# A change to a kernel

A Trainium2 kernel in raw Bass. Each change is traced through the code before it is run; then its result is given, and at the end why.

## The inputs

From the reference program:

~~~python
kernel_name = 'mk_seq_preln_d2_jaxref_r4_4d40c8'
~~~

The reference program's inputs, by name, type and shape:

~~~text
L0_attn_x: float32 [8, 512, 256]
L0_attn_wq: float32 [256, 256]
L0_attn_bq: float32 [256]
L0_attn_wk: float32 [256, 256]
L0_attn_bk: float32 [256]
L0_attn_wv: float32 [256, 256]
L0_attn_bv: float32 [256]
L0_attn_wo: float32 [256, 256]
L0_attn_bo: float32 [256]
L0_attn_cos: float32 [800, 16]
L0_attn_sin: float32 [800, 16]
L0_ffn_router_weight: float32 [256, 8]
L0_ffn_w1: float32 [8, 256, 704]
L0_ffn_w2: float32 [8, 352, 256]
L1_attn_ln_g: float32 [256]
L1_attn_ln_b: float32 [256]
L1_attn_W_in: float32 [1024, 256]
L1_attn_conv_w: float32 [512, 1, 4]
L1_attn_conv_b: float32 [512]
L1_attn_W_x: float32 [48, 512]
L1_attn_W_dt: float32 [512, 16]
L1_attn_b_dt: float32 [512]
L1_attn_A_log: float32 [512, 16]
L1_attn_Dp: float32 [512]
L1_attn_W_out: float32 [256, 512]
L1_ffn_gate_W: float32 [256, 8]
L1_ffn_gate_b: float32 [8]
L1_ffn_expert_W: float32 [8, 256, 256]
L1_ffn_expert_b: float32 [8, 256]
~~~

## The kernel

This version passes the check below. Parts that the changes do not touch are left out, as marked.

~~~python
from contextlib import ExitStack
import numpy as np
import concourse.bass as bass
from concourse import mybir
ALU = mybir.AluOpType
ACT = mybir.ActivationFunctionType
AX = mybir.AxisListType
F32 = mybir.dt.float32
F32R = mybir.dt.float32r
P = 128
D = 256
NB, T = 8, 512
NT = NB * T // P
NH = 16
DK = D // NH
NJ = D // DK
SCALE = DK ** -0.5
HEADS = (0, 2, 1, 3)
def wait(eng, sem, value):
    if not isinstance(value, int) or value > 0:
        eng.wait_ge(sem, value)
def attention_phase(nc, all_sems, A, x_out):
    with ExitStack() as ctx:
        sb = lambda name, shape, dt=F32: ctx.enter_context(nc.sbuf_tensor("at_" + name, shape, dt))
        sem = lambda name: all_sems("at_" + name)
        x_in = A["x"]
        ident = sb("ident", [P, P])
        cosb, sinb, signb = (sb(n, [P, D]) for n in ("cosb", "sinb", "signb"))
        cols = sb("cols", [P, 11])
        bqk = sb("bqk", [P, 4])
        wraw = sb("wraw", [P, 2, 2, D])
        wrot = sb("wrot", [P, 2, D])
        w_hi = sb("w_hi", [P, 2, 2, D], F32R)
        w_lo = sb("w_lo", [P, 2, 2, D], F32R)
# ... lines 35 to 38 left out
        eps = sb("eps", [P, 1])
        xin = sb("xin", [P, 4, D])
        stats = sb("stats", [P, 6])
# ... lines 42 to 53 stand in the diff
        mx = sb("mx", [P, 2, 16])
        nm = sb("nm", [4, 512])
        nm_parts = sb("nm_parts", [4, 2, 512], F32R)
        probs = sb("probs", [P, 4, 4, 512])
        oc = sb("oc", [P, 512])
        sums = sb("sums", [P, 512])
# ... lines 60 to 66 stand in the diff
        o_ps = ctx.enter_context(nc.psum_tensor("at_o_ps", [P, 512], F32))
        f_ps = ctx.enter_context(nc.psum_tensor("at_f_ps", [P, 512], F32))
        w_in, wprep, const_set = sem("w_in"), sem("wprep"), sem("const_set")
        x_loaded = [sem(f"x_loaded{r}") for r in range(4)]
        stats_done, aggr_done = sem("stats_done"), sem("aggr_done")
        ln_done, rsq_done = sem("ln_done"), sem("rsq_done")
        pool_chain = sem("pool_chain")
# ... lines 74 to 80 stand in the diff
        mT_ready, nm_made, nm_hi_ready, nm_ready, nm_stored, nm_rows = (sem(n) for n in ("mT_ready", "nm_made", "nm_hi_ready", "nm_ready", "nm_stored", "nm_rows"))
# ... lines 82 to 90 stand in the diff
                first = [(ident, A["ident"]), (cosb, A["cosb"]), (sinb, A["sinb"]), (signb, A["signb"]),
                         (cols, A["at_cols"]), (wv, A["wvT"].rearrange("(k c) e -> c k e", k=2)),
                         (bvt, A["bvt"]), (wo, A["wo_pad"]), (bo, A["bo_rep"])]
                for dst, src in first:
                    sp.dma_start(dst[tuple(slice(None) for _ in dst.shape)], src).then_inc(w_in, 16)
                for m in range(2):
                    if m:
                        sp.wait_ge(wprep, 5)
                    for v, n in enumerate((("wqT", "wqTs"), ("wkT", "wkTs"))[m]):
                        sp.dma_start(wraw[:, v, :, :], A[n].rearrange("(k c) e -> c k e", k=2)).then_inc(w_in, 16)
                def load_stack(u):
                    r, n = u % 4, u // 4
# ... lines 103 to 114 stand in the diff
                    wait(sp, nm_rows, 32 * (u - 3))
                    sp.dma_start(nscr[r].rearrange("s h (c n) -> c (s h) n", c=4),
                                 nm_parts[:, :, :].bitcast(F32).rearrange("c s (h n) -> c (s h) n", h=4)).then_inc(nm_stored, 16)
                    sp.wait_ge(nm_stored, 16 * (u + 1))
                    for half in range(2):
# ... lines 120 to 146 stand in the diff
                        n = t // 4
                        wait(sp, x_stored, 16 * (n - 1))
                        sp.dma_start(xo[:, n % 2, :, :], x_in[n * 4 * P:(n + 1) * 4 * P, :].rearrange("(k p) c -> p k c", p=P)).then_inc(xo_loaded, 16)
                sp.wait_ge(x_stored, 16 * NB)
            @block.gpsimd
            def _(pool):
                fills = [(eps[:, :], 1e-5), (vau[:, :, :, :, :], 1.0), (qst[:, :, :, :].bitcast(F32), 0.0)]
                fills += [(kst[a:a + 32, :, :, :].bitcast(F32), v) for a, v in ((0, 0.0), (32, 1.0), (64, 0.0), (96, 1.0))]
                for n, (dst, value) in enumerate(fills):
                    wait(pool, const_set, n)
                    pool.memset(dst, value).then_inc(const_set, 1)
                def chain(ins, count):
# ... lines 159 to 189 stand in the diff
                        chain(pool.tensor_tensor(a, y, y, ALU.mult), 5 * u + 1)
                        chain(pool.tensor_tensor(b, v, eps[:, :], ALU.add), 5 * u + 2)
                        chain(pool.tensor_tensor(a, a, b, ALU.mult), 5 * u + 3)
                        chain(pool.tensor_scalar(a, a, -0.5, 1.5, ALU.mult, ALU.add), 5 * u + 4)
                        chain(pool.tensor_tensor(y, y, a, ALU.mult), 5 * u + 5)
                    if t % 4 == 3 and tile(t) is not None:
                        n = t // 4
                        pool.wait_ge(xo_loaded, 16 * (n + 1))
                        bo_all = bo[:, :].unsqueeze(1).broadcast_to([P, 4, D])
                        pool.tensor_tensor(xo[:, n % 2, :, :], xo[:, n % 2, :, :], bo_all, ALU.add).then_inc(xo_biased, 1)
            @block.scalar
            def _(act):
# ... lines 202 to 208 left out
                for t in SLOTS:
                    for k in range(16):
                        if tile(t) is not None:
                            exp(t, k)
                        if k == 3 and (u := tile(t - 1)) is not None:
                            act.wait_ge(pv_done, 4 * u + 4)
                            wait(act, oT_ready, u)
                            act.activation(oc[:, :], o_ps[:, :], ACT.Copy).then_inc(oc_ready, 1)
                        if k == 5 and (u := tile(t + 1)) is not None:
                            act.wait_ge(mT_ready, u + 1)
                            wait(act, nm_ready, u)
                            act.activation(nm[:, :], f_ps[0:4, :], ACT.Copy, scale=-1.0).then_inc(nm_made, 1)
                        if k == 8 and (u := tile(t - 1)) is not None:
                            act.wait_ge(sums_ready, u + 1)
                            act.activation(rsum[:, 0, :], sums[:, :], ACT.Ln).then_inc(lsum_done, 1)
                        if k == 9 and (u := tile(t - 1)) is not None:
# ... lines 225 to 242 stand in the diff
                def link(ins):
                    done[0] += 1
                    ins.then_inc(wprep, 1)
                    dve.wait_ge(wprep, done[0])
                dve.wait_ge(w_in, 16 * 11)
                link(dve.tensor_tensor(sinb[:, :], sinb[:, :], signb[:, :], ALU.mult))
                for m in range(2):
                    if m:
                        dve.wait_ge(w_in, 16 * 13)
                    for kt in range(2):
                        link(dve.tensor_tensor(wraw[:, 1, kt, :], wraw[:, 1, kt, :], sinb[:, :], ALU.mult)) if kt == 0 else \
                            dve.tensor_tensor(wraw[:, 1, kt, :], wraw[:, 1, kt, :], sinb[:, :], ALU.mult).then_inc(wprep, 1)
                    done[0] += 1
                    cos2 = cosb[:, :].unsqueeze(1).broadcast_to([P, 2, D])
                    dve.wait_ge(wprep, done[0])
                    link(dve.tensor_tensor(wrot[:, :, :], wraw[:, 0, :, :], cos2, ALU.mult))
                    link(dve.tensor_tensor(wrot[:, :, :], wrot[:, :, :], wraw[:, 1, :, :], ALU.add))
                    link(dve.tensor_copy(w_hi[:, m, :, :], wrot[:, :, :]))
                    link(dve.tensor_tensor(w_lo[:, m, :, :], wrot[:, :, :], w_hi[:, m, :, :], ALU.subtract))
                link(dve.tensor_tensor(cols[:, 9:10], cols[:, 9:10], cols[:, 10:11], ALU.mult))
                link(dve.tensor_scalar(cols[:, 4:8], cols[:, 4:8], cols[:, 9:10], None, ALU.mult))
                link(dve.tensor_scalar(bqk[:, :], cols[:, 0:4], cols[:, 8:9], None, ALU.mult))
                link(dve.tensor_tensor(bqk[:, :], bqk[:, :], cols[:, 4:8], ALU.add))
# ... lines 266 to 275 left out
                for t in SLOTS:
                    ahead = tile(t + 2)
                    if (p := tile(t - 6)) is not None:
                        n, a = p // 4, p % 4
                        dve.wait_ge(xo_biased, n + 1)
# ... lines 281 to 293 stand in the diff
                    max_pair(ahead, 2)
                    if (u := tile(t - 1)) is not None:
# ... lines 296 to 313 stand in the diff
                        v_in = f_ps[:, 0:256].rearrange("p (h c d) -> p h c d", h=4, d=DK)
                        v_b = bvt[:, :].rearrange("p (c d) -> p c d", d=DK).unsqueeze(1).broadcast_to([P, 4, 4, DK])
                        dve.tensor_tensor(vau[:, u % 4, :, :, 0:DK], v_in, v_b, ALU.add).then_inc(v_ready, 1)
                    max_pair(ahead, 6)
                    max_pair(ahead, 7)
            @block.tensor
            def _(pe):
                pe.wait_ge(w_in, 16 * 13)
                pe.wait_ge(wprep, 17)
                pe.wait_ge(const_set, 7)
                def of_head(stack, r, h, rows, chunk=None):
                    half = slice(64 * (h // 2), 64 * (h // 2) + rows)
                    return stack[half, r, h % 2, :] if chunk is None else stack[half, r, h % 2, chunk * P:(chunk + 1) * P]
# ... lines 327 to 332 left out
                def scores(u, m):
                    if m == 0:
                        pe.wait_ge(stack_ready[u % 4], 192 * (u // 4 + 1))
# ... lines 336 to 340 left out
                def values(t, c):
                    pe.wait_ge(exp_done, 16 * t + 4 * c + 4)
                    if c == 0:
                        wait(pe, oc_ready, t)
                        pe.wait_ge(v_ready, t + 1)
# ... lines 346 to 348 left out
                def maxima_T(u):
                    pe.wait_ge(max_done, 8 * u + 8)
# ... lines 351 to 377 stand in the diff
                    pe.wait_ge(oT_ready, 4 * n + 4)
# ... lines 379 to 385 stand in the diff
                            scores_T(t, k)
                        if k % 2 and (u := tile(t + 2)) is not None:
                            scores(u, k // 2)
                        if k == 2 and (u := tile(t - 1)) is not None:
# ... lines 390 to 412 stand in the diff
    def begin(self, n):
        self.base, self.count = n * self.per_batch, 0
# ... lines 415 to 422 left out
def batch_slots(eng, slot):
    slot(-1, 1, (0, 0))
    slot(0, 0, (1, 1))
    with eng.Fori(0, (NB - 2) // 2) as i:
        slot(2 * i + 1, 1, (2 * i + 2, 0))
        slot(2 * i + 2, 0, (2 * i + 3, 1))
    slot(NB - 1, 1, None)
def dve_normalise(dve, steps, passed, x, xn, stats, mv, rs, eps, var_ready, rs_ready, xn_ready, n, part):
# ... lines 431 to 439 left out
    else:
# ... lines 441 to 443 left out
        steps(dve.tensor_scalar(b, v, eps, None, ALU.add))
        steps(dve.tensor_tensor(a, a, b, ALU.mult))
        steps(dve.tensor_scalar(a, a, -0.5, 1.5, ALU.mult, ALU.add))
        steps(dve.tensor_tensor(rs[:, 3, :], y, a, ALU.mult))
        for k in range(4):
            last = dve.tensor_scalar(xn[:, k, :], x[:, k, :], mv[:, k, 0:1], rs[:, 3, k:k + 1], ALU.subtract, ALU.mult)
        last.then_inc(xn_ready, 1)
def dve_top2(dve, steps, p, order, work, small, both=True):
    bc = lambda s: s.unsqueeze(2).broadcast_to([P, 4, 8])
    m, m1, c = work[:, 0], work[:, 1], work[:, 2]
    steps(dve.tensor_reduce(small[:, 0, :], p, AX.X, ALU.add))
# ... lines 455 to 457 left out
    for r, mask in enumerate((m, m1)):
# ... lines 459 to 463 left out
        if r == 0:
            left = work[:, 3]
            steps(dve.scalar_tensor_tensor(left, mask, -2.0, p, ALU.mult, ALU.add))
    if not both:
        return m, m1
    steps(dve.tensor_tensor(m, m, m1, ALU.add))
    return m
def moe_swiglu_phase(nc, sem, A, x_in, x_out):
    E, F = 8, 352
    FT = [(0, 128), (128, 128), (256, 96)]
    SLOTS = 2 * NT + E
    STRIDE = 6
    N_STEPS = 4 + 3 + 5 + 1 + 14 + 1
    with ExitStack() as ctx:
        sb = lambda name, shape, dt=F32: ctx.enter_context(nc.sbuf_tensor("m0_" + name, shape, dt))
        ident = sb("ident", [P, P])
# ... lines 480 to 484 left out
        steps_of = sb("steps_of", [P, NT])
        slot_no = sb("slot_no", [1, SLOTS])
        eps = sb("eps", [P, 1])
        x = sb("x", [P, 2, 4, D])
        xn = sb("xn", [P, 2, 4, D])
        stats, mv, rs = sb("stats", [P, 4, 6]), sb("mv", [P, 4, 2]), sb("rs", [P, 4, 4])
        xT = sb("xT", [P, 2, T])
        work, small = sb("work", [P, 4, 4, E]), sb("small", [P, 4, 4])
        route = sb("route", [P, 3, 4, E])
        both = sb("both", [P, 4, E])
        routes = sb("routes", [P, 5, NT, E])
        upto = sb("upto", [P, E, NT])
        cmp = sb("cmp", [P, E, NT])
        ends, starts, ntiles = (sb(q, [P, E]) for q in ("ends", "starts", "ntiles"))
        row = sb("row", [P, NT, E])
        scr2 = sb("scr2", [P, NT, E])
        pos_f, pos = sb("pos_f", [P, NT, 2]), sb("pos", [P, NT, 2], mybir.dt.int32)
        prob = sb("prob", [P, NT, 2])
        expert_f, expert = sb("expert_f", [1, SLOTS]), sb("expert", [1, SLOTS], mybir.dt.int32)
        lcmp = sb("lcmp", [1, SLOTS, E])
# ... lines 505 to 507 left out
        xs = xn
# ... lines 509 to 513 left out
        xs_d = nc.dram_tensor("m0_xs_list", (SLOTS * P, D), F32, kind="Internal").ap()
        o_d = nc.dram_tensor("m0_o_list", (SLOTS * P, D), F32, kind="Internal").ap()
        xn_d = nc.dram_tensor("m0_xn_rows", (NB * T, D), F32, kind="Internal").ap()
        y_ps = ctx.enter_context(nc.psum_tensor("m0_y_ps", [P, 2, 2, 512], F32))
        f_ps = ctx.enter_context(nc.psum_tensor("m0_f_ps", [P, 2, T], F32))
        o_ps = ctx.enter_context(nc.psum_tensor("m0_o_ps", [P, 512], F32))
        r_ps = ctx.enter_context(nc.psum_tensor("m0_r_ps", [P, 512], F32))
        names = """const_in w_hi w_ready steps var_ready ln_ready rs_ready xn_ready xn_stored xT_ps xT_ready logits z_ready
                   exp_ready both_ready ranks routed const_set zeroed gsteps expert_set idx_ready
                   xs_ps hi_ready lo_ready y_ready silu_ready g_ready gT_ps gT_hi_ready gT_lo_ready o_ready o_copied half x_done x_stored"""
        S = {q: sem("m0_" + q) for q in names.split()}
# ... lines 525 to 544 left out
        def batches(eng, slot):
            slot(0, 0)
            slot(1, 1)
            with eng.Fori(1, NB // 2) as i:
                slot(2 * i, 0)
                slot(2 * i + 1, 1)
        def ahead_batches(eng, slot):
            slot(0, 0)
            slot(1, 1)
            with eng.Fori(1, NB // 2 - 1) as i:
# ... lines 555 to 561 left out
        with nc.Block() as block:
            @block.sync
            def _(sp):
                sp.dma_start(x[:, 0, :, :], x_in[0:T, :].rearrange("(k p) c -> p k c", p=P)).then_inc(x_loaded[0], 16)
                for dst, src in ((ident[:, :], A["ident"]), (rw[:, :, :], A["m0_rw"]), (order[:, :, :], A["order"]), (tri[:, :, :], A["tri"]),
                                 (steps_of[:, :], A["steps_of"]), (slot_no[:, :], A["slot_no"])):
                    sp.dma_start(dst, src).then_inc(S["const_in"], 16)
                sp.dma_start(x[:, 1, :, :], x_in[T:2 * T, :].rearrange("(k p) c -> p k c", p=P)).then_inc(x_loaded[1], 16)
                def slot(n, b):
                    for j, (r, parts) in enumerate(pieces(n, b)):
                        wait(sp, S["w_ready"], 3 * n + j - 1)
                        for dst, src, _, _ in parts:
                            sp.dma_start(dst, src).then_inc(w_in[r], 16)
                    sp.wait_ge(S["xn_ready"], n + 1)
                    sp.dma_start(xn_d[bass.ds(n * T, T), :].rearrange("(k p) c -> p k c", p=P), xn[:, b, :, :]).then_inc(S["xn_stored"], 16)
# ... lines 577 to 586 left out
                sp.wait_ge(S["xn_stored"], 16 * NB)
                sp.wait_ge(S["zeroed"], 16 * (SLOTS // 4))
            @block.gpsimd
            def _(pool):
                pool.memset(eps[:, :], 1e-5).then_inc(S["const_set"], 1)
                pool.memset(rows_b[:, :, :], 0.0).then_inc(S["const_set"], 1)
                def slot(n, b):
                    for j, (r, parts) in enumerate(pieces(n, b)):
                        pool.wait_ge(S["w_hi"], 3 * n + j + 1)
# ... lines 596 to 600 left out
            def _(act):
                act.preload_act_table_set("natural_log_exp_and_others")
                act.wait_ge(S["const_set"], 1)
                def split(n, b, j):
                    r, parts = list(pieces(n, b))[j]
# ... lines 606 to 609 left out
                    last.then_inc(S["w_hi"], 1)
                def slot(n, b):
# ... lines 612 to 618 left out
                    act.activation(xT[:, :, :], f_ps[:, :, :], ACT.Copy).then_inc(S["xT_ready"], 1)
# ... lines 620 to 625 left out
            def _(dve):
                steps = Steps(dve, S["steps"], N_STEPS)
                dve.wait_ge(S["const_in"], 16 * 6)
                def slot(n, b):
# ... lines 630 to 642 left out
                    dve.tensor_tensor(route[:, 0, :, :], z_in, small[:, 0, :].unsqueeze(2).broadcast_to([P, 4, E]), ALU.subtract).then_inc(S["z_ready"], 1)
                    dve.wait_ge(S["exp_ready"], n + 1)
                    first, second = dve_top2(dve, steps, route[:, 0, :, :], order[:, :, :], work, small, both=False)
# ... lines 646 to 648 left out
                    dve.tensor_tensor(both[:, :, :], first, second, ALU.add).then_inc(S["both_ready"], 1)
# ... lines 650 to 658 left out
            def _(pe):
                pe.wait_ge(S["const_in"], 16 * 6)
                def slot(n, b):
# ... lines 662 to 667 left out
                    pe.wait_ge(S["xT_ready"], n + 1)
# ... lines 669 to 707 left out
        with nc.Block() as block:
            @block.sync
            def _(sp):
                def slot(n, b):
                    if not is_int(n) or n > 1:
                        sp.wait_ge(scattered[b], 8 * parity_count(n, b) - 128)
                    sp.dma_start(xn[:, b, :, :], xn_d[bass.ds(n * T, T), :].rearrange("(k p) c -> p k c", p=P)).then_inc(xs_loaded[b], 16)
# ... lines 715 to 724 left out
            def _(pool):
                def slot(n, b):
# ... lines 727 to 730 left out
                    for k in range(4):
                        for c in range(2):
                            pool.indirect_dma_start(xs_d, bass.IndirectOffsetOnAxis(ap=idx[:, b, k, c:c + 1], axis=0), xn[:, b, k, :], None).then_inc(scattered[b], 16)
                batches(pool, slot)
                for r in range(2):
                    pool.wait_ge(scattered[r], 64 * NB)
        with nc.Block() as block:
# ... lines 738 to 745 left out
            def tile(t, lag):
                t = t + lag
                return None if is_int(t) and not 0 <= t < SLOTS else t
# ... lines 749 to 755 left out
            def _(sp):
# ... lines 757 to 764 left out
                for r in range(2):
                    sp.wait_ge(o_stored[r], 16 * (SLOTS // 2))
            @block.scalar
            def _(act):
                def slot(t, r, k=None):
                    if (q := tile(t, 1)) is not None:
                        act.wait_ge(S["xs_ps"], q + 1)
                        wait(act, S["y_ready"], q - 1)
                        act.activation(xsT_hi[:, 1 - r, :, :], f_ps[:, 0, 0:2 * P].rearrange("p (k t) -> p k t", k=2), ACT.Copy).then_inc(S["hi_ready"], 1)
# ... lines 774 to 777 left out
                    if (q := tile(t, -1)) is not None:
# ... lines 779 to 781 left out
                        act.activation(gT_hi[0:96, 1 - r, 2, :], gT_in(2, 3), ACT.Copy).then_inc(S["gT_hi_ready"], 1)
                slots(act, slot)
            @block.vector
            def _(dve):
                def slot(t, r, k=None):
                    if (q := tile(t, 1)) is not None:
                        dve.wait_ge(S["hi_ready"], q + 1)
                        dve.tensor_tensor(xsT_lo[:, 1 - r, :, :], f_ps[:, 0, 0:2 * P].rearrange("p (k t) -> p k t", k=2), xsT_hi[:, 1 - r, :, :],
                                          ALU.subtract).then_inc(S["lo_ready"], 1)
# ... lines 791 to 793 left out
                    if (q := tile(t, -1)) is not None:
                        dve.wait_ge(S["gT_hi_ready"], q + 1)
                        dve.tensor_tensor(gT_lo[:, 1 - r, 0:2, :], gT_in(0, 2), gT_hi[:, 1 - r, 0:2, :], ALU.subtract)
                        dve.tensor_tensor(gT_lo[0:96, 1 - r, 2, :], gT_in(2, 3), gT_hi[0:96, 1 - r, 2, :], ALU.subtract).then_inc(S["gT_lo_ready"], 1)
# ... lines 798 to 804 left out
            def _(pe):
# ... lines 806 to 809 left out
                def slot(t, r, k=None):
# ... lines 811 to 819 left out
                    if (q := tile(t, 0)) is not None:
# ... lines 821 to 823 left out
                        for half in range(2):
                            parts = [(xt, w, kt) for kt in range(2) for xt, w in ((xsT_hi, w1_hi), (xsT_lo, w1_hi), (xsT_hi, w1_lo))]
# ... lines 826 to 835 left out
                    if (q := tile(t, -2)) is not None:
# ... lines 837 to 839 left out
                        parts = [(gg, w, f) for f in range(3) for gg, w in ((gT_hi, w2_hi), (gT_lo, w2_hi), (gT_hi, w2_lo))]
# ... lines 841 to 846 left out
        with nc.Block() as block:
            rows_in = [[xn[:, 0], xn[:, 1]], [xT[:, :, :].rearrange("p k (a c) -> p (k a) c", a=2), rows_b]]
            @block.sync
            def _(sp):
# ... lines 851 to 861 left out
                sp.wait_ge(S["x_stored"], 16 * NB)
            @block.gpsimd
            def _(pool):
                def slot(n, b):
                    pool.wait_ge(S["idx_ready"], NB + n + 1)
# ... lines 867 to 876 left out
            def _(dve):
# ... lines 878 to 884 left out
                def add(n, b):
                    dve.wait_ge(tiles_loaded[b], 16 * (SLOTS // 2) + parity_count(n, b))
                    dve.wait_ge(gathered[b], 8 * parity_count(n, b))
                    dve.wait_ge(S["idx_ready"], NB + n + 1)
                    for c in range(2):
                        for k in range(4):
                            ins = dve.scalar_tensor_tensor(x[:, b, k, :], rows_in[b][c][:, k, :], pr[:, b, k, c:c + 1], x[:, b, k, :], ALU.mult, ALU.add)
                        if c == 0:
                            ins.then_inc(S["half"], 1)
                            dve.wait_ge(S["half"], n + 1)
# ... lines 895 to 901 left out
def moe_linear_phase(nc, sem, A, x_in, x_out):
    E, PAIRS = 8, 4
    DVE_AT, ACT_AT, PE_AT, LOW_AT = (3, 5, 10, 11), (4, 9, 11, 15), (9, 11, 15), 10
    N_STEPS = 4 + 3 + 5 + 3 + 15 + 4
    with ExitStack() as ctx:
        sb = lambda name, shape, dt=F32: ctx.enter_context(nc.sbuf_tensor("m1_" + name, shape, dt))
        ident = sb("ident", [P, P])
        w_hi, w_lo = (sb(f"w_{s}", [P, PAIRS, 2, 2 * D], F32R) for s in ("hi", "lo"))
# ... lines 910 to 916 left out
        xn = sb("xn", [P, 4, D])
        stats, mv, rs = sb("stats", [P, 4, 6]), sb("mv", [P, 4, 2]), sb("rs", [P, 4, 4])
        xT = sb("xT", [P, 2, T])
        xT_hi, xT_lo = (sb(f"xT_{s}", [P, 2, 2, T], F32R) for s in ("hi", "lo"))
# ... lines 921 to 926 left out
        f_ps = ctx.enter_context(nc.psum_tensor("m1_f_ps", [P, 2, T], F32))
# ... lines 928 to 937 left out
        def low(pool, n, b):
            pool.wait_ge(xT_ready, n + 1)
            pool.wait_ge(xT_hi_ready, n + 1)
            if not isinstance(n, int) or n > 1:
                pool.wait_ge(o_ready, UNITS * (n - 1))
            pool.tensor_tensor(xT_lo[:, b, :, :], xT[:, :, :], xT_hi[:, b, :, :], ALU.subtract).then_inc(xT_lo_ready, 1)
        with nc.Block() as block:
            @block.sync
            def _(sp):
                sp.dma_start(x[:, 0, :, :], x_in[0:T, :].rearrange("(k p) c -> p k c", p=P)).then_inc(x_loaded[0], 16)
                for dst, src in ((ident[:, :], A["ident"]), (gw[:, :, :], A["m1_gw"]), (gb[:, :], A["m1_gb"]), (eb[:, :], A["m1_eb"]),
                                 (order[:, :, :], A["order"])):
                    sp.dma_start(dst, src).then_inc(const_in, 16)
# ... lines 951 to 966 left out
                sp.wait_ge(x_stored, 16 * NB)
            @block.gpsimd
            def _(pool):
                pool.memset(eps[:, :], 1e-5).then_inc(const_set, 1)
                low(pool, 0, 0)
                for e in range(PAIRS):
                    pool.wait_ge(w_hi_s, e + 1)
                    pool.tensor_tensor(w_lo[:, e, :, :], raw[:, e, :, :], w_hi[:, e, :, :], ALU.subtract).then_inc(w_ready, 1)
                def add_odd(n, b, u):
                    k, e = u // PAIRS, u % PAIRS
                    for j in (e - 1, e):
                        if j > 0:
# ... lines 979 to 981 left out
                            pool.tensor_tensor(odd[:, k, :], odd[:, k, :], odd_in[:, j - 1, :], ALU.add).then_inc(odd_added, 1)
                    if e == PAIRS - 1:
                        pool.wait_ge(odd_added, q + 1)
                        pool.wait_ge(acc_done, UNITS // 2 * n + 2 * (k + 1))
                        pool.tensor_tensor(x[:, b, k, :], x[:, b, k, :], odd[:, k, :], ALU.add).then_inc(tile_done, 1)
# ... lines 987 to 996 left out
            def _(act):
                act.preload_act_table_set("natural_log_exp_and_others")
                act.wait_ge(const_set, 1)
                def before(n, b, part):
# ... lines 1001 to 1006 left out
                    if part == 1:
                        act.wait_ge(xT_ps, n + 1)
                        wait(act, xT_lo_ready, n)
# ... lines 1010 to 1012 left out
                        act.activation(xT[:, :, :], f_ps[:, :, :], ACT.Copy).then_inc(xT_ready, 1)
                        act.activation(xT_hi[:, b, :, :], f_ps[:, :, :], ACT.Copy).then_inc(xT_hi_ready, 1)
# ... lines 1015 to 1017 left out
                    if part == 3:
# ... lines 1019 to 1021 left out
                        act.activation(combT[:, b, :], f_ps[0:E, 0, :], ACT.Copy).then_inc(combT_ready, 1)
# ... lines 1023 to 1035 left out
                def slot(n, b, following):
                    if isinstance(n, int) and n < 0:
                        for part in range(3):
                            before(0, 0, part)
                        for e in range(PAIRS):
                            if e == 0:
                                act.wait_ge(w_in, 16 * PAIRS)
                            act.activation(w_hi[:, e, :, :], raw[:, e, :, :], ACT.Copy).then_inc(w_hi_s, 1)
# ... lines 1044 to 1053 left out
            def _(dve):
                steps = Steps(dve, steps_s, N_STEPS)
                dve.wait_ge(const_in, 80)
                def before(n, b, part):
# ... lines 1058 to 1065 left out
                    if part == 2:
# ... lines 1067 to 1072 left out
                        dve.tensor_tensor(p[:, :, :], p[:, :, :], bc(small[:, 0, :]), ALU.subtract).then_inc(z_ready, 1)
# ... lines 1074 to 1084 left out
                def accumulate(n, b, u):
# ... lines 1086 to 1088 left out
                    if u % PAIRS == 0 and k % 2 == 0:
                        dve.wait_ge(b_ready, 2 * n + k // 2 + 1)
                        dve.tensor_tensor(x[:, b, k:k + 2, :], b_ps[:, k // 2, :].rearrange("p (a c) -> p a c", a=2), x[:, b, k:k + 2, :],
                                          ALU.add).then_inc(b_added, 1)
# ... lines 1093 to 1117 left out
            def _(pe):
                pe.wait_ge(const_in, 80)
                def before(n, b, part):
# ... lines 1121 to 1127 left out
                    if part == 1:
                        pe.wait_ge(xT_hi_ready, n + 1)
# ... lines 1130 to 1138 left out
                def slot(n, b, following):
# ... lines 1140 to 1143 left out
                    pe.wait_ge(xT_lo_ready, n + 1)
                    pe.wait_ge(combT_ready, n + 1)
                    for u in range(UNITS):
# ... lines 1147 to 1159 left out
                        parts = [(xt, w, kt) for kt in range(2) for xt, w in ((xT_hi, w_hi), (xT_lo, w_hi), (xT_hi, w_lo))]
# ... lines 1161 to 1167 left out
DS, DTR = 16, 16
ND = DI // P
# ... lines 1170 to 1182 left out
def mamba_phase(nc, sem, A, x_in, x_out):
    with ExitStack() as ctx:
        sb = lambda name, shape, dt=F32: ctx.enter_context(nc.sbuf_tensor("mb_" + name, shape, dt))
        ident = sb("ident", [P, P])
# ... lines 1187 to 1197 left out
        xn = sb("xn", [P, 4, D])
# ... lines 1199 to 1213 left out
        scr = nc.dram_tensor("mb_scr", (2, 2 * DS, T), F32, kind="Internal").ap()
# ... lines 1215 to 1217 left out
        f_ps = ctx.enter_context(nc.psum_tensor("mb_f_ps", [P, 2, T], F32))
# ... lines 1219 to 1222 left out
        S = {q: sem("mb_" + q) for q in names.split()}
# ... lines 1224 to 1235 left out
        def fill(n, kind, i):
# ... lines 1237 to 1241 left out
            if isinstance(n, int):
                parts = [before(m) for m in range(-1, n)] + [before(n, at)]
                return bank, sum(p[0] for p in parts), sum(p[1] for p in parts) + 1
            parts = [before(-1), before(0), before(1, at)]
# ... lines 1246 to 1253 left out
        def slots(eng, unit, run, lag=0, end=None):
            every = range(ND * NP)
            def slot(n, b, _):
                first = isinstance(n, int) and n < 0
# ... lines 1258 to 1279 left out
        with nc.Block() as block:
            @block.sync
            def _(sp):
# ... lines 1283 to 1286 left out
                for dst, src in ((ident[:, :], A["ident"]), (cols[:, :, 0:7], A["mb_cols"]), (lnc[:, :, :], A["mb_ln"]), (a_neg[:, :, :], A["mb_alog"]),
# ... lines 1288 to 1290 left out
                    sp.dma_start(dst, src).then_inc(S["const_in"], 16)
# ... lines 1292 to 1342 left out
            def _(act):
# ... lines 1344 to 1366 left out
                def run(kind, i, n, m, b):
                    if kind in ("z", "tr", "xi", "conv", "dt", "dt0"):
                        bank, used, ready = fill(n, kind, i)
# ... lines 1370 to 1427 left out
            def _(dve):
# ... lines 1429 to 1466 left out
                def run(kind, i, n, m, b):
                    if kind in ("out", "tr"):
                        bank, used, ready = fill(n, kind, i)
# ... lines 1470 to 1512 left out
            def _(pe):
# ... lines 1514 to 1531 left out
                def run(kind, i, n, m, b):
# ... lines 1533 to 1543 left out
                    bank, used, ready = fill(n, kind, i)
                    out = f_ps[:, bank, :]
                    wait(pe, f_used[bank], used)
                    if kind == "out":
                        pe.wait_ge(S["y_lo_ready"], ND * m + ND)
                        for a in range(2):
                            tok = slice((2 * i + a) * P, (2 * i + a + 1) * P)
                            parts = [(yy, w, d) for d in range(ND) for yy, w in ((y_hi, wo_hi), (y_lo, wo_hi), (y_hi, wo_lo))]
                            for c, (yy, w, d) in enumerate(parts):
                                last = pe.matmul(out[:, a * D:(a + 1) * D], yy[:, d, tok], w[:, d, :], start=(c == 0), stop=(c == 3 * ND - 1))
                    elif kind in ("xi", "z"):
# ... lines 1555 to 1558 left out
                        parts = [(w, h, kt) for kt in range(2) for w, h in ((wi_hi, hT_hi), (wi_lo, hT_hi), (wi_hi, hT_lo))]
# ... lines 1560 to 1581 left out
def four_phases(nc, A, x4):
    x1, x2, x3 = (nc.dram_tensor(f"x{i}", (NB * T, D), F32, kind="Internal").ap() for i in (1, 2, 3))
    passed = nc.alloc_semaphore(name="passed")
    phases = ((attention_phase, (x1,)), (moe_swiglu_phase, (x1, x2)), (mamba_phase, (x2, x3)), (moe_linear_phase, (x3, x4)))
    for phase, ends in phases:
        used = []
        def sem(name):
            if name == "passed":
                return passed
            used.append(nc.alloc_semaphore(name=name))
            return used[-1]
# ... lines 1593 to 1646 left out
~~~

## The check

Each version is built for the chip and then run in the instruction-level simulator with its race detector on. The run must end, and the outputs must be finite and agree with the reference within bounds. A version can fail by a data race, a semaphore race, a deadlock, NaN or inf, wrong values, a read of memory that it has not written, or a refusal by the build. The simulator fills memory that was never written with NaN and refuses most reads of bytes that still belong to an earlier tile.

## Change 1, to the kernel above

~~~diff
--- before.py
+++ after.py
@@ -42,12 +42,12 @@
         mv = sb("mv", [P, 4, 2])
         rs = sb("rs", [P, 4, 4])
         xn = sb("xn", [P, D])
-        xT = sb("xT", [P, 4, 2, P])
-        xT_hi = sb("xT_hi", [P, 2, P], F32R)
-        xT_lo = sb("xT_lo", [P, 2, P], F32R)
-        qk = sb("qk", [P, 4, P])
-        qk_hi = sb("qk_hi", [P, 4, P], F32R)
-        qk_lo = sb("qk_lo", [P, 4, P], F32R)
+        xT = sb("xT", [P, 4, 2, T])
+        xT_hi = sb("xT_hi", [P, 2, 2, T], F32R)
+        xT_lo = sb("xT_lo", [P, 2, 2, T], F32R)
+        qk = sb("qk", [P, 2, T])
+        qk_hi = sb("qk_hi", [P, 2, T], F32R)
+        qk_lo = sb("qk_lo", [P, 2, T], F32R)
         qst = sb("qst", [P, 4, 2, 512], F32R)
         kst = sb("kst", [P, 4, 2, 512], F32R)
         vau = sb("vau", [P, 4, 4, 4, 32])
@@ -60,7 +60,7 @@
         rsum = sb("rsum", [P, 2, 512])
         oT = sb("oT", [P, 2, 4, 512])
         xo = sb("xo", [P, 2, 4, D])
-        scr = nc.dram_tensor("at_scr", (4, 2, 2, DK, 4, NJ, 32), F32, kind="Internal").ap()
+        scr = nc.dram_tensor("at_scr", (2, 2, 2, DK, NH, NJ, 32), F32, kind="Internal").ap()
         nscr = nc.dram_tensor("at_nscr", (4, 2, 4, 512), F32, kind="Internal").ap()
         s_ps = ctx.enter_context(nc.psum_tensor("at_s_ps", [P, 2, 2, 512], F32))
         t_ps = ctx.enter_context(nc.psum_tensor("at_t_ps", [P, 2, 512], F32))
@@ -74,7 +74,7 @@
         xn_ready = sem("xn_ready")
         xT_ps_ready, xT_ready, xT_hi_ready, xT_lo_ready = (sem(n) for n in ("xT_ps_ready", "xT_ready", "xT_hi_ready", "xT_lo_ready"))
         qk_ps_ready, qk_ready, qk_hi_ready, qk_lo_ready = (sem(n) for n in ("qk_ps_ready", "qk_ready", "qk_hi_ready", "qk_lo_ready"))
-        scr_written = sem("scr_written")
+        scr_written = [[sem(f"scr_written{n}{b}") for b in range(2)] for n in range(2)]
         stack_ready = [sem(f"stack_ready{r}") for r in range(4)]
         v_ps_ready, v_ready = sem("v_ps_ready"), sem("v_ready")
         s_ready, max_done = sem("s_ready"), sem("max_done")
@@ -82,9 +82,12 @@
         t_ready, exp_done, pv_done = sem("t_ready"), sem("exp_done"), sem("pv_done")
         oc_ready, sums_ready, lsum_done, rsum_ready, oT_ready = (sem(n) for n in ("oc_ready", "sums_ready", "lsum_done", "rsum_ready", "oT_ready"))
         xo_loaded, xo_biased, wo_ready, xo_ready, x_stored = (sem(n) for n in ("xo_loaded", "xo_biased", "wo_ready", "xo_ready", "x_stored"))
-        SLOTS = range(-8, NT + 6)
+        SLOTS = range(-15, NT + 6)
         def tile(t):
             return t if 0 <= t < NT else None
+        def chunk(t):
+            q = t + 8
+            return q if 0 <= q < 4 * NB else None
         with nc.Block() as block:
             @block.sync
             def _(sp):
@@ -103,12 +106,13 @@
                     if u == 0:
                         sp.wait_ge(const_set, 7)
                     wait(sp, t_ready, 16 * (u - 3))
-                    sp.wait_ge(scr_written, 128 * (u + 1))
+                    for b in range(2):
+                        sp.wait_ge(scr_written[n % 2][b], 64 * (n // 2 + 1))
                     for kind, m, st, at in ((0, 0, qst, 0), (0, 0, qst, 32), (0, 1, kst, 0), (0, 1, kst, 16), (1, 0, qst, 16), (1, 1, kst, 32)):
                         for half in range(2):
                             row = 64 * half + at
                             sp.dma_start(st[row:row + 16, r, :, :].bitcast(F32).rearrange("d h n -> d (h n)"),
-                                         scr[r, kind, m, :, 2 * half:2 * half + 2].rearrange("d h j k -> d (h j k)")).then_inc(stack_ready[r], 16)
+                                         scr[n % 2, kind, m, :, 4 * r + 2 * half:4 * r + 2 * half + 2].rearrange("d h j k -> d (h j k)")).then_inc(stack_ready[r], 16)
                 def load_maxima(u):
                     r = u % 4
                     sp.wait_ge(nm_ready, u + 1)
@@ -120,27 +124,29 @@
                         at = 64 * half + 48
                         sp.dma_start(qst[at:at + 2, r, :, :].bitcast(F32).rearrange("s h n -> s (h n)"),
                                      nscr[r, :, 2 * half:2 * half + 2].rearrange("s h n -> s (h n)")).then_inc(nm_rows, 16)
-                def write_scratch(u):
-                    r, n = u % 4, u // 4
-                    wait(sp, stack_ready[r], 192 * n)
-                    for kind, src, ready in ((0, qk_hi, qk_hi_ready), (1, qk_lo, qk_lo_ready)):
-                        sp.wait_ge(ready, u + 1)
-                        for a in range(4):
-                            to = scr[r, kind, a // 2, :, :, 8 * (a % 2):8 * (a % 2) + 8, :].rearrange("d h j k -> j d h k")
-                            sp.dma_start(to, src[:, a, :].bitcast(F32)).then_inc(scr_written, 16)
+                def write_scratch(q):
+                    n, a = q // 4, q % 4
+                    if a == 0:
+                        for r in range(4):
+                            wait(sp, stack_ready[r], 192 * (n - 1))
+                    to = lambda kind: scr[n % 2, kind, a // 2, :, :, 8 * (a % 2):8 * (a % 2) + 8, :].rearrange("d h j k -> j d h k")
+                    sp.wait_ge(qk_hi_ready, q + 1)
+                    sp.dma_start(to(0), qk_hi[:, q % 2, :].bitcast(F32)).then_inc(scr_written[n % 2][a % 2], 16)
+                    sp.wait_ge(qk_lo_ready, q + 1)
+                    sp.dma_start(to(1), qk_lo[:, q % 2, :].bitcast(F32)).then_inc(scr_written[n % 2][a % 2], 16)
                 def store(n):
                     sp.wait_ge(xo_ready, 4 * (n + 1))
                     sp.dma_start(x_out[n * 4 * P:(n + 1) * 4 * P, :].rearrange("(k p) c -> p k c", p=P), xo[:, n % 2, :, :]).then_inc(x_stored, 16)
                 for t in SLOTS:
                     if (u := tile(t + 3)) is not None:
                         load_stack(u)
-                    if (u := tile(t + 8)) is not None:
+                    if (u := tile(t + 15)) is not None:
                         wait(sp, xn_ready, u - 3)
                         sp.dma_start(xin[:, u % 4, :], x_in[u * P:(u + 1) * P, :]).then_inc(x_loaded[u % 4], 16)
                     if (u := tile(t + 1)) is not None:
                         load_maxima(u)
-                    if (u := tile(t + 4)) is not None:
-                        write_scratch(u)
+                    if (q := chunk(t)) is not None:
+                        write_scratch(q)
                     if t % 4 == 1 and t >= 9:
                         store((t - 9) // 4)
                     if t % 4 == 2 and tile(t) is not None:
@@ -159,31 +165,33 @@
                     ins.then_inc(pool_chain, 1)
                     pool.wait_ge(pool_chain, count)
                 for t in SLOTS:
-                    if (u := tile(t + 4)) is not None:
+                    if (u := tile(t + 11)) is not None:
+                        n, cols_u = u // 4, slice((u % 4) * P, (u % 4 + 1) * P)
                         pool.wait_ge(xT_ready, u + 1)
-                        wait(pool, qk_ps_ready, u)
-                        pool.tensor_copy(xT_hi[:, :, :], xT[:, u % 4, :, :]).then_inc(xT_hi_ready, 1)
+                        wait(pool, qk_ps_ready, 4 * (n - 1))
+                        pool.tensor_copy(xT_hi[:, n % 2, :, cols_u], xT[:, n % 4, :, cols_u]).then_inc(xT_hi_ready, 1)
                         pool.wait_ge(xT_hi_ready, u + 1)
-                        pool.tensor_tensor(xT_lo[:, :, :], xT[:, u % 4, :, :], xT_hi[:, :, :], ALU.subtract).then_inc(xT_lo_ready, 1)
+                        pool.tensor_tensor(xT_lo[:, n % 2, :, cols_u], xT[:, n % 4, :, cols_u], xT_hi[:, n % 2, :, cols_u], ALU.subtract).then_inc(xT_lo_ready, 1)
                     if (u := tile(t + 1)) is not None:
                         pool.wait_ge(nm_made, u + 1)
                         wait(pool, nm_stored, 16 * u)
                         pool.tensor_copy(nm_parts[:, 0, :], nm[:, :]).then_inc(nm_hi_ready, 1)
                         pool.wait_ge(nm_hi_ready, u + 1)
                         pool.tensor_tensor(nm_parts[:, 1, :], nm[:, :], nm_parts[:, 0, :], ALU.subtract).then_inc(nm_ready, 1)
-                    if (u := tile(t + 4)) is not None:
-                        pool.wait_ge(qk_ready, u + 1)
-                        wait(pool, scr_written, 128 * u)
-                        pool.tensor_copy(qk_hi[:, :, :], qk[:, :, :]).then_inc(qk_hi_ready, 1)
-                        pool.wait_ge(qk_hi_ready, u + 1)
-                        pool.tensor_tensor(qk_lo[:, :, :], qk[:, :, :], qk_hi[:, :, :], ALU.subtract).then_inc(qk_lo_ready, 1)
+                    if (q := chunk(t)) is not None:
+                        b = q % 2
+                        pool.wait_ge(qk_ready, q + 1)
+                        wait(pool, scr_written[(q - 2) // 4 % 2][b], 64 * ((q - 2) // 8) + 32 * ((q - 2) % 4 // 2 + 1) if q > 1 else 0)
+                        pool.tensor_copy(qk_hi[:, b, :], qk[:, b, :]).then_inc(qk_hi_ready, 1)
+                        pool.wait_ge(qk_hi_ready, q + 1)
+                        pool.tensor_tensor(qk_lo[:, b, :], qk[:, b, :], qk_hi[:, b, :], ALU.subtract).then_inc(qk_lo_ready, 1)
                     if (u := tile(t - 1)) is not None:
                         n, r = u // 4, u % 4
                         pool.wait_ge(rsum_ready, u + 1)
                         wait(pool, wo_ready, 4 * (n - 1))
                         pool.tensor_tensor(oT[:, n % 2, r, :].rearrange("p (k j) -> p j k", j=NJ), oc[:, :].rearrange("p (j k) -> p j k", j=NJ),
                                            rsum[:, 1, :].rearrange("p (j k) -> p j k", j=NJ), ALU.mult).then_inc(oT_ready, 1)
-                    if (u := tile(t + 7)) is not None:
+                    if (u := tile(t + 14)) is not None:
                         p = u % 4
                         pool.wait_ge(rsq_done, u + 1)
                         y, v, a, b = rs[:, p, 1:2], mv[:, p, 1:2], rs[:, p, 2:3], rs[:, p, 3:4]
@@ -225,18 +233,13 @@
                             act.wait_ge(lsum_done, u + 1)
                             wait(act, oT_ready, u)
                             act.activation(rsum[:, 1, :], rsum[:, 0, :], ACT.Exp, scale=-1.0).then_inc(rsum_ready, 1)
-                        if k == 11 and (u := tile(t + 7)) is not None:
+                        if k == 11 and (u := tile(t + 14)) is not None:
                             act.wait_ge(aggr_done, u + 1)
                             wait(act, xn_ready, u - 3)
                             act.activation(rs[:, u % 4, 0:1], mv[:, u % 4, 1:2], ACT.Ln, bias=eps[:, :]).then_inc(ln_done, 1)
-                        if k == 12 and (u := tile(t + 7)) is not None:
+                        if k == 12 and (u := tile(t + 14)) is not None:
                             act.wait_ge(ln_done, u + 1)
                             act.activation(rs[:, u % 4, 1:2], rs[:, u % 4, 0:1], ACT.Exp, scale=-0.5).then_inc(rsq_done, 1)
-                        if k == 13 and (u := tile(t + 5)) is not None:
-                            act.wait_ge(xT_ps_ready, u + 1)
-                            wait(act, xT_lo_ready, u - 3)
-                            wait(act, v_ps_ready, u - 3)
-                            act.activation(xT[:, u % 4, :, :], f_ps[:, 0:2 * P].rearrange("p (k t) -> p k t", k=2), ACT.Copy).then_inc(xT_ready, 1)
             @block.vector
             def _(dve):
                 done = [0]
@@ -281,13 +284,13 @@
                         dve.wait_ge(wo_ready, p + 1)
                         dve.tensor_tensor(xo[:, n % 2, a, :], f_ps[:, 0:D], xo[:, n % 2, a, :], ALU.add).then_inc(xo_ready, 1)
                     max_pair(ahead, 0)
-                    if (u := tile(t + 5)) is not None:
+                    if (u := tile(t + 12)) is not None:
                         dve.wait_ge(pool_chain, 5 * u + 5)
                         wait(dve, xT_ps_ready, u)
                         dve.tensor_scalar(xn[:, :], xin[:, u % 4, :], mv[:, u % 4, 0:1], rs[:, u % 4, 1:2],
                                           ALU.subtract, ALU.mult).then_inc(xn_ready, 1)
                     max_pair(ahead, 1)
-                    if (u := tile(t + 7)) is not None:
+                    if (u := tile(t + 14)) is not None:
                         dve.wait_ge(x_loaded[u % 4], 16 * (u // 4 + 1))
                         wait(dve, aggr_done, u)
                         dve.bn_stats(stats[:, :], xin[:, u % 4, :]).then_inc(stats_done, 1)
@@ -296,18 +299,23 @@
                         dve.wait_ge(oc_ready, u + 1)
                         wait(dve, lsum_done, u)
                         dve.stream_shuffle(sums[:, :], oc[:, :], [16 + q % 16 for q in range(32)]).then_inc(sums_ready, 1)
-                    if (u := tile(t + 7)) is not None:
+                    if (u := tile(t + 14)) is not None:
                         dve.wait_ge(stats_done, u + 1)
                         wait(dve, xn_ready, u - 3)
                         dve.bn_aggr(mv[:, u % 4, :], stats[:, :]).then_inc(aggr_done, 1)
                     max_pair(ahead, 3)
-                    if (u := tile(t + 4)) is not None:
-                        dve.wait_ge(qk_ps_ready, u + 1)
-                        wait(dve, qk_lo_ready, u)
-                        b_all = bqk[:, :].unsqueeze(2).broadcast_to([P, 4, P])
-                        dve.tensor_tensor(qk[:, :, :], f_ps[:, :].rearrange("p (a t) -> p a t", a=4), b_all, ALU.add).then_inc(qk_ready, 1)
+                    if (q := chunk(t)) is not None:
+                        dve.wait_ge(qk_ps_ready, q + 1)
+                        wait(dve, qk_lo_ready, q - 1)
+                        dve.tensor_scalar(qk[:, q % 2, :], f_ps[:, :], bqk[:, q % 4:q % 4 + 1], None, ALU.add).then_inc(qk_ready, 1)
                     max_pair(ahead, 4)
                     max_pair(ahead, 5)
+                    if (u := tile(t + 12)) is not None:
+                        dve.wait_ge(xT_ps_ready, u + 1)
+                        wait(dve, xT_lo_ready, u - 15)
+                        wait(dve, v_ps_ready, u - 15)
+                        dve.tensor_copy(xT[:, u // 4 % 4, :, (u % 4) * P:(u % 4 + 1) * P],
+                                        f_ps[:, 2 * P:4 * P].rearrange("p (k t) -> p k t", k=2)).then_inc(xT_ready, 1)
                     if (u := tile(t + 2)) is not None:
                         dve.wait_ge(v_ps_ready, u + 1)
                         wait(dve, pv_done, 4 * (u - 3))
@@ -351,27 +359,26 @@
                     for h in range(4):
                         last = pe.transpose(f_ps[0:4, h * P:(h + 1) * P], mx[:, u % 2, 4 * h:4 * h + 4], ident[:, :])
                     last.then_inc(mT_ready, 1)
-                def queries_keys(u):
-                    pe.wait_ge(xT_lo_ready, u + 1)
-                    for a in range(4):
-                        m, et = a // 2, a % 2
-                        parts = [(wt, xt, kt) for kt in range(2) for wt, xt in ((w_hi, xT_hi), (w_lo, xT_hi), (w_hi, xT_lo))]
-                        for n3, (wt, xt, kt) in enumerate(parts):
-                            last = pe.matmul(f_ps[:, a * P:(a + 1) * P], wt[:, m, kt, et * P:(et + 1) * P], xt[:, kt, :],
-                                             start=(n3 == 0), stop=(n3 == 5))
+                def queries_keys(q):
+                    n, a = q // 4, q % 4
+                    m, et = a // 2, a % 2
+                    pe.wait_ge(xT_lo_ready, 4 * n + 4)
+                    parts = [(wt, xt, kt) for kt in range(2) for wt, xt in ((w_hi, xT_hi), (w_lo, xT_hi), (w_hi, xT_lo))]
+                    for n3, (wt, xt, kt) in enumerate(parts):
+                        last = pe.matmul(f_ps[:, :], wt[:, m, kt, et * P:(et + 1) * P], xt[:, n % 2, kt, :], start=(n3 == 0), stop=(n3 == 5))
                     last.then_inc(qk_ps_ready, 1)
                 def project_values(u):
                     for h in range(4):
                         for kt in range(2):
                             for jj in range(4):
                                 wv_j = wv[:, kt, :].rearrange("p (c j d) -> p j c d", c=4, j=4)[:, jj, :, :]
-                                last = pe.matmul(f_ps[32 * jj:32 * jj + 32, 64 * h:64 * h + 64], xT[:, u % 4, kt, 32 * h:32 * h + 32],
+                                last = pe.matmul(f_ps[32 * jj:32 * jj + 32, 64 * h:64 * h + 64], xT[:, u // 4 % 4, kt, u % 4 * P + 32 * h:u % 4 * P + 32 * h + 32],
                                                  wv_j, start=(kt == 0), stop=(kt == 1), skip_group_check=True)
                     last.then_inc(v_ps_ready, 1)
                 def tokens_T(u):
                     pe.wait_ge(xn_ready, u + 1)
                     for kt in range(2):
-                        last = pe.transpose(f_ps[:, kt * P:(kt + 1) * P], xn[:, kt * P:(kt + 1) * P], ident[:, :])
+                        last = pe.transpose(f_ps[:, (2 + kt) * P:(3 + kt) * P], xn[:, kt * P:(kt + 1) * P], ident[:, :])
                     last.then_inc(xT_ps_ready, 1)
                 def project_out(p):
                     n, a = p // 4, p % 4
@@ -379,7 +386,7 @@
                     for gg in range(4):
                         last = pe.matmul(f_ps[:, 0:D], oT[:, n % 2, gg, a * P:(a + 1) * P], wo[:, gg, :], start=(gg == 0), stop=(gg == 3))
                     last.then_inc(wo_ready, 1)
-                f_free = None
+                f_free = ()
                 for t in SLOTS:
                     for k in range(16):
                         if tile(t) is not None:
@@ -390,23 +397,26 @@
                             values(u, 3)
                         if k in (6, 10, 14) and tile(t) is not None:
                             values(t, (k - 6) // 4)
-                        if k in (4, 7, 10, 12, 15) and f_free:
-                            pe.wait_ge(*f_free)
+                        if k in (4, 8, 11, 15):
+                            for free in f_free:
+                                pe.wait_ge(*free)
                         if k == 4 and (u := tile(t + 1)) is not None:
                             maxima_T(u)
-                            f_free = nm_made, u + 1
-                        if k == 7 and (u := tile(t + 4)) is not None:
-                            queries_keys(u)
-                            f_free = qk_ready, u + 1
-                        if k == 10 and (u := tile(t + 2)) is not None:
-                            project_values(u)
-                            f_free = v_ready, u + 1
-                        if k == 12 and (u := tile(t + 5)) is not None:
-                            tokens_T(u)
-                            f_free = xT_ready, u + 1
+                            f_free = ((nm_made, u + 1),)
+                        if k == 8 and (q := chunk(t)) is not None:
+                            queries_keys(q)
+                            f_free = ((qk_ready, q + 1),)
+                        if k == 11:
+                            first, last = tile(t + 2), tile(t + 12)
+                            if first is not None:
+                                project_values(first)
+                            if last is not None:
+                                tokens_T(last)
+                            done = [(s, u + 1) for s, u in ((v_ready, first), (xT_ready, last)) if u is not None]
+                            f_free = done or f_free
                         if k == 15 and (u := tile(t - 5)) is not None:
                             project_out(u)
-                            f_free = xo_ready, u + 1
+                            f_free = ((xo_ready, u + 1),)
 class Steps:
     def __init__(self, eng, sem, per_batch):
         self.eng, self.sem, self.per_batch = eng, sem, per_batch
~~~

### Trace

1. Hunks in order.
- Buffers: `xT` becomes [P,4,2,512], `xT_hi`/`xT_lo` [P,2,2,512], and `qk`, `qk_hi`, `qk_lo` [P,2,512].
- DRAM: `scr` goes from four tile slots to two batch slots with 16 groups of 32 tokens.
- Semaphores: `scr_written` becomes a 2x2 set.
- `SLOTS` starts at -15, and `chunk(t)` = t+8 covers 0..31.
- SP: `load_stack` waits and source index, `write_scratch(q)`, input load at t+15.
- Pool: xT split at t+11, qk split per chunk, Newton chain at t+14.
- ACT: Ln/Exp at t+14, xT copy removed.
- DVE: xn at t+12, stats at t+14, qk by `tensor_scalar`, xT copy taken over.
- PE: `queries_keys(q)` fills all of `f_ps`, transposes go to columns 256:512, events at k = 4, 8, 11, 15, and `f_free` is a tuple or list.

2. Space. Growth is 12288 + 2*7168 + 3*2048 = 32768 bytes per partition. The printed buffers, plus wv, bvt, wo and bo at their evident sizes, come to about 189 KB against roughly 208 KiB usable (212992 bytes). The gap exceeds 20 KB. There is room, unless the omitted lines hold something unexpected.

3. Start-up. Tile 0 is loaded at slot -15, gets stats at -14 and `xn` at -12, is transposed and copied at -12, and is split at -11. Tile 3 is split at -8. `queries_keys(0)` at slot -8 waits `xT_lo_ready` >= 4, and Pool's split is the first thing it does in that slot. For q=31 (slot 23) the wait is 32, reached by tile 31 at slot 20. No deadlock there.

4. `xT` ring. Does the copy of tile u overwrite live data? It replaces tile u-16. `wait(dve, xT_lo_ready, u - 15)` covers Pool's reads and `wait(dve, v_ps_ready, u - 15)` covers PE's. For u=16 both are 1, and tile 0 was projected at slot -2, before slot 4. `project_values(u)` has no wait of its own for xT, but tile u's `xT_ready` sat in `f_free` and was waited at k=15 of slot u-12, ten slots earlier. Ordered.

5. `xT_hi`/`xT_lo` ring of two batches. Pool waits `qk_ps_ready` >= 4*(n-1). For n=2 that is 4: chunks 0..3 of batch 0 are complete. They run at slots -8..-5, and the first split of batch 2 is at slot -3. Since each chunk's increment is on its last matmul, and matmuls complete in program order, all reads are over.

6. `qk` pair. DVE waits `qk_lo_ready` >= q-1, so chunk q-2 has been read before its slot is rewritten. Bias: `bqk[:, q%4:q%4+1]` is [P,1], and index a = 2m+et is the axis the old broadcast used. One PSUM tensor and one SBUF pointer scalar are legal on VectorE; the output is fp32 in SBUF.

7. `qk_hi`/`qk_lo` against DMAs. Each chunk adds 32 to `scr_written[n%2][a%2]`. For q=2 Pool waits [0][0] >= 32. For q=4, (q-2)=2 gives [0][0] >= 64. For q=5 it is [0][1] >= 64; for q=6, [1][0] >= 32. For q=10, (q-2)=8 gives [0][0] >= 64+32 = 96, right for chunk 0, 2 and 8. For q=31, chunk 29 has n=7, a=1: 64*3+32 = 224 on [1][1], and three earlier odd batches gave 192. All exact.
Can increments of another DMA fill a wait? The Trainium skill's DMA page warns about two in-flight DMAs on one semaphore. The hi and lo DMAs share one, but every wait asks for their full sum. The next chunk on the same semaphore is issued only after `qk_hi_ready`, which Pool gives after waiting for chunk q-2 in full. The two parities b have separate semaphores, so neighbouring chunks cannot mix.

8. `scr` reuse. `write_scratch(4n)` overwrites batch n-2 at slot 4n-8. The last reader is `load_stack(4n-5)`, also in slot 4n-8, and SP issues it first. The four waits `stack_ready[r]` >= 192*(n-1) stand for n-1 loads of 12 DMAs of 16. For n=2: 192, one load per r. For n=7: 1152 = 6 loads. The last load waits `t_ready` >= 16*(4n-8), tiles through 4n-9, all in PE's earlier slot. No cycle.

9. `scr` read. `load_stack(u)` waits both parities at 64*(n//2+1). Batch n finishes writing at SP slot 4n-5, and its first load is at 4n-3. Index: 512 tokens are 16 groups of 32, and tile r owns groups 4r..4r+3; halves take 2 each. Sizes: 16*2*16*32 = 16384 against st's 16*2*512 = 16384. On the write side [8,16,16,32] against [128,512] is 65536 each, with d stride 8192 = 16*512, so d and h still merge. Innermost runs are 32 elements, giving 2048 runs, far below the descriptor limit.

10. `f_ps` bank. At k=4 PE waits the last reader (`xo_ready` or earlier), at k=8 `nm_made`, at k=11 `qk_ready`, at k=15 both `v_ready` and `xT_ready`. When an event is absent, `f_free` keeps the old value, and `done or f_free` does likewise.
At k=11 there are two writers and two readers. Could DVE read V in columns 0:256 while PE still transposes into 256:512? That would be a PSUM collision by the skill's bank rule. DVE's order settles it: the xT copy waits `xT_ps_ready` >= u+1 first, and only then is V read. When `tile(t+12)` is None there is no transpose. The copy itself starts after the last transpose, and projection precedes transposes on PE. Does the transpose clearing bits hurt V? Its accumulation is already finished.

11. Cross-engine cycles inside a slot. DVE's qk step follows `max_pair(ahead, 3)`, whose scores PE issues at k=7, before `queries_keys` at k=8. The xT copy follows max 5, whose scores are issued at k=11 ahead of the `f_free` wait. PE's k=15 wait needs only the DVE steps behind `xT_ready` and `v_ready`. `tokens_T` waits `xn_ready`, produced after max 0, which needs `pool_chain` from Pool slot t-2. ACT k=11/12 needs `aggr_done`, after max 2. Details of `max_pair` are left out, but the positions are consistent with two score buffers.

12. xin, mv, rs rings. Load of tile t+15 waits `xn_ready` >= t+12, produced at DVE slot t-1. mv and rs are reused at distance 4 with `xn_ready` >= u-3, while stats lead xn by 2. `xn` waits `xT_ps_ready` >= u. All hold.

13. Names and removals. The ACT copy took its three waits away, and the DVE copy has equivalents. `done`, `first`, `last` on PE are local to that function. `f_free` starts as (), so the loop is safe. Three extra semaphores are small.

14. Weighing: no fault is found. The riskiest new access is the shared k=11 use of the `f_ps` bank; it is closed by `dve.wait_ge(xT_ps_ready, u + 1)` standing before the V read, plus both entries in `f_free`. Next is the `scr` reuse, closed by `wait(sp, stack_ready[r], 192 * (n - 1))`. The forecast is that the version will pass; the residual risk lies in the omitted lines.

Verdict before the run: it passes the check (chance of passing: 88 in 100).

### Result

The version passed the check. It also gave the right result on a Trainium2 chip.

## Why change 1 passed

A near version failed with a data race:

~~~text
PsumBankConflict: PSUM bank conflict (core 0): DVE READ(at_f_ps) and the earlier PE WRITE(at_f_ps) both use PSUM bank 7, partitions 0-31, and nothing orders them: the earlier instruction is PE instruction #108 and engine DVE is only synchronized with PE instructions through #106.
Prior Instruction I-5454 :  PE Matmult out=[dt.float32@at_f_ps_set+384:[[512, 128], [1, 128]]] in=[dt.float32@at_ident_set:[[128, 128], [1, 128]], dt.float32@at_xn_set+128:[[256, 128], [1, 128]]] start_tensor_calc=True stop_tensor_calc=True is_transpose=True tile_size=(128, 128) tile_position=(0, 0)  update:S[at_xT_ps_ready]++1
[cut]
~~~

From that version to this one:

~~~diff
--- before.py
+++ after.py
@@ -311,4 +311,10 @@
                     max_pair(ahead, 4)
                     max_pair(ahead, 5)
+                    if (u := tile(t + 12)) is not None:
+                        dve.wait_ge(xT_ps_ready, u + 1)
+                        wait(dve, xT_lo_ready, u - 15)
+                        wait(dve, v_ps_ready, u - 15)
+                        dve.tensor_copy(xT[:, u // 4 % 4, :, (u % 4) * P:(u % 4 + 1) * P],
+                                        f_ps[:, 2 * P:4 * P].rearrange("p (k t) -> p k t", k=2)).then_inc(xT_ready, 1)
                     if (u := tile(t + 2)) is not None:
                         dve.wait_ge(v_ps_ready, u + 1)
@@ -317,10 +323,4 @@
                         v_b = bvt[:, :].rearrange("p (c d) -> p c d", d=DK).unsqueeze(1).broadcast_to([P, 4, 4, DK])
                         dve.tensor_tensor(vau[:, u % 4, :, :, 0:DK], v_in, v_b, ALU.add).then_inc(v_ready, 1)
-                    if (u := tile(t + 12)) is not None:
-                        dve.wait_ge(xT_ps_ready, u + 1)
-                        wait(dve, xT_lo_ready, u - 15)
-                        wait(dve, v_ps_ready, u - 15)
-                        dve.tensor_copy(xT[:, u // 4 % 4, :, (u % 4) * P:(u % 4 + 1) * P],
-                                        f_ps[:, 2 * P:4 * P].rearrange("p (k t) -> p k t", k=2)).then_inc(xT_ready, 1)
                     max_pair(ahead, 6)
                     max_pair(ahead, 7)
~~~

At k == 11, PE puts two jobs into the one `f_ps` bank. `project_values` fills columns 0:256, then `tokens_T` transposes into 256:512. `v_ps_ready` is incremented before the transposes, so waiting on it does not cover them.

The printed DVE order keeps this safe. The xT copy with `dve.wait_ge(xT_ps_ready, u + 1)` stands before the V read, and that increment sits on the last transpose. PE's next fill waits for both `v_ready` and `xT_ready`.

The near version read V first. Its message names a PE transpose at `at_f_ps` +384 that updates `at_xT_ps_ready`, which is the kt = 1 transpose. DVE was ordered only through #106. The message says just `DVE READ(at_f_ps)`, so the V read is the likely reader, and #106 is likely the last V matmul.

The columns are disjoint, but the deciding rule is per bank and quadrant. The PSUM skill page states it, and the message reports bank 7, partitions 0-31. By that page such a collision on the chip raises an error, and the reads mostly return wrong data. The near version on a chip: not run. This version passed the simulator and also gave the right result on a chip.

The trace in hindsight. Step 10 decided it: it asked whether DVE could read V "while PE still transposes into 256:512" and closed that with the `xT_ps_ready` wait standing first, exactly what the near version lacks. Recounted: growth 32768 bytes, the scratch waits 32, 64, 96 and 224, and 1152 for six loads all agree with the code. Step 2 assumed sizes for buffers in left-out lines; the build settles that the space suffices. Step 11 rested on the left-out `max_pair` and `scores` bodies; the run settles that no deadlock arises.

To carry over. When two PE jobs share a PSUM bank without a reader's wait between them, check that the first reader on another engine waits for the later job, even if its own columns were finished earlier.
